# Starting values for seven groups of cross-engine semaphores, with every wait on them raised by one, and one ScalarE wait dropped

A Trainium2 kernel in raw Bass, reviewed for correctness before it was run.

## The reference

~~~python
import numpy as np
import jax
import jax.numpy as jnp
def _softmax(x, axis=-1):
    return jax.nn.softmax(x, axis=axis)
def _gelu(x):
    return jax.nn.gelu(x, approximate=True)
def _silu(x):
    return jax.nn.silu(x)
def _sigmoid(x):
    return jax.nn.sigmoid(x)
def _layernorm(x, axis=-1, eps=1e-05):
    m = jnp.mean(x, axis=axis, keepdims=True)
    v = jnp.var(x, axis=axis, keepdims=True)
    return (x - m) / jnp.sqrt(v + eps)
def _scatter_add(tgt, idx, src, axis=0):
    return tgt.at[idx].add(src)
def _segment_sum(src, seg, n):
    return jax.ops.segment_sum(src, seg, n)
kernel_name = 'mk_seq_postln_d1_jaxref_r8_bf8295'
def setup_inputs(seed: int=0):
    np.random.seed(seed)
    _w = jnp.asarray
    def _L0_attn_setup():
        import jax, jax.numpy as jnp
        import numpy as np
        B, T, D_MODEL = (2, 256, 256)
        N_HEADS, D_HEAD = (16, 128)
        MAX_SEQ_LEN = 256
        LOGIT_SOFTCAP = 50.0
        EPS = 1e-06
        def precompute_rope(dim, max_seq_len, theta=10000.0):
            freqs = 1.0 / theta ** (np.arange(0, dim, 2, dtype=np.float32) / dim)
            t = np.arange(max_seq_len, dtype=np.float32)
            angles = np.outer(t, freqs)
            return (jnp.asarray(np.cos(angles)), jnp.asarray(np.sin(angles)))
        def rmsnorm(x, w):
            return x * jax.lax.rsqrt(jnp.mean(x * x, axis=-1, keepdims=True) + EPS) * w
        def apply_rope(x, cos, sin):
            n = x.shape[1]
            x1, x2 = (x[..., ::2], x[..., 1::2])
            c = cos[:n][None, :, None, :]
            s = sin[:n][None, :, None, :]
            out = jnp.stack([x1 * c - x2 * s, x1 * s + x2 * c], axis=-1)
            return out.reshape(x.shape)
        key = jax.random.key(seed)
        ks = jax.random.split(key, 6)
        x = jax.random.normal(ks[0], (B, T, D_MODEL), dtype=jnp.float32)
        wq = 0.02 * jax.random.normal(ks[1], (N_HEADS * D_HEAD, D_MODEL), dtype=jnp.float32)
        wk = 0.02 * jax.random.normal(ks[2], (N_HEADS * D_HEAD, D_MODEL), dtype=jnp.float32)
        wv = 0.02 * jax.random.normal(ks[3], (N_HEADS * D_HEAD, D_MODEL), dtype=jnp.float32)
        wo = 0.02 * jax.random.normal(ks[4], (D_MODEL, N_HEADS * D_HEAD), dtype=jnp.float32)
        q_norm_w = jnp.ones((D_HEAD,), dtype=jnp.float32)
        k_norm_w = jnp.ones((D_HEAD,), dtype=jnp.float32)
        rope_cos, rope_sin = precompute_rope(D_HEAD, MAX_SEQ_LEN)
        return {'x': x, 'wq': wq, 'wk': wk, 'wv': wv, 'wo': wo, 'q_norm_w': q_norm_w, 'k_norm_w': k_norm_w, 'rope_cos': rope_cos, 'rope_sin': rope_sin}
    _L0_attn_in = _L0_attn_setup()
    def _L0_ffn_setup():
        import jax, jax.numpy as jnp
        import numpy as np
        B, S, H = (1, 128, 256)
        I = 176
        E = 32
        K = 6
        G = 8
        TG = 3
        NSH = 2
        SCALE = 16.0
        C = 48
        def _moe_forward(x3, gate_w, w_gate_up, w_down, ws_gate_up, ws_down):
            b, s, h = x3.shape
            x = x3.reshape(-1, h)
            T = x.shape[0]
            logits = x @ gate_w.T
            grouped = logits.reshape(T, G, E // G)
            group_scores = jnp.max(grouped, axis=-1)
            _, group_idx = jax.lax.top_k(group_scores, TG)
            group_keep = jnp.zeros((T, G), bool).at[jnp.arange(T)[:, None], group_idx].set(True)
            masked = jnp.where(group_keep[..., None], grouped, 0.0)
            scores = masked.reshape(T, E)
            probs = jax.nn.softmax(scores.astype(jnp.float32), axis=-1)
            topk_w, topk_idx = jax.lax.top_k(probs, K)
            topk_w = topk_w * SCALE
            flat_e = topk_idx.reshape(-1)
            tok_idx = jnp.repeat(jnp.arange(T), K)
            oh = jax.nn.one_hot(flat_e, E, dtype=jnp.int32)
            pos = jnp.take_along_axis(jnp.cumsum(oh, axis=0) - 1, flat_e[:, None], axis=1)[:, 0]
            valid = pos < C
            slot = jnp.where(valid, flat_e * C + pos, E * C)
            buf = jnp.zeros((E * C + 1, h), x.dtype).at[slot].set(x[tok_idx])
            xb = buf[:E * C].reshape(E, C, h)
            gu = jnp.einsum('ech,ehf->ecf', xb, w_gate_up)
            g, u = jnp.split(gu, 2, axis=-1)
            act = jax.nn.silu(g) * u
            yb = jnp.einsum('eci,eih->ech', act, w_down)
            yflat = jnp.concatenate([yb.reshape(E * C, h), jnp.zeros((1, h), yb.dtype)], axis=0)
            y_pairs = yflat[slot].reshape(T, K, h)
            out = jnp.einsum('tk,tkh->th', topk_w.astype(x.dtype), y_pairs)
            gu_s = x @ ws_gate_up
            gs, us = jnp.split(gu_s, 2, axis=-1)
            out = out + jax.nn.silu(gs) * us @ ws_down
            return out.reshape(b, s, h)
        key = jax.random.key(seed)
        ks = jax.random.split(key, 6)
        s = 0.02
        return {'hidden_states': jax.random.normal(ks[0], (B, S, H), jnp.float32), 'gate_w': jax.random.normal(ks[1], (E, H), jnp.float32) * s, 'w_gate_up': jax.random.normal(ks[2], (E, H, 2 * I), jnp.float32) * s, 'w_down': jax.random.normal(ks[3], (E, I, H), jnp.float32) * s, 'ws_gate_up': jax.random.normal(ks[4], (H, 2 * I * NSH), jnp.float32) * s, 'ws_down': jax.random.normal(ks[5], (I * NSH, H), jnp.float32) * s}
    _L0_ffn_in = _L0_ffn_setup()
    _d = {'L0_attn_x': _L0_attn_in['x'], 'L0_attn_wq': _L0_attn_in['wq'], 'L0_attn_wk': _L0_attn_in['wk'], 'L0_attn_wv': _L0_attn_in['wv'], 'L0_attn_wo': _L0_attn_in['wo'], 'L0_attn_q_norm_w': _L0_attn_in['q_norm_w'], 'L0_attn_k_norm_w': _L0_attn_in['k_norm_w'], 'L0_attn_rope_cos': _L0_attn_in['rope_cos'], 'L0_attn_rope_sin': _L0_attn_in['rope_sin'], 'L0_ffn_gate_w': _L0_ffn_in['gate_w'], 'L0_ffn_w_gate_up': _L0_ffn_in['w_gate_up'], 'L0_ffn_w_down': _L0_ffn_in['w_down'], 'L0_ffn_ws_gate_up': _L0_ffn_in['ws_gate_up'], 'L0_ffn_ws_down': _L0_ffn_in['ws_down']}
    _x0 = _d['L0_attn_x']
    _d['L0_attn_x'] = jax.random.normal(jax.random.fold_in(jax.random.key(seed), 1), (2, 1024, 256), dtype=_x0.dtype)
    del _x0
    return _d
def reference(L0_attn_x, L0_attn_wq, L0_attn_wk, L0_attn_wv, L0_attn_wo, L0_attn_q_norm_w, L0_attn_k_norm_w, L0_attn_rope_cos, L0_attn_rope_sin, L0_ffn_gate_w, L0_ffn_w_gate_up, L0_ffn_w_down, L0_ffn_ws_gate_up, L0_ffn_ws_down):
    def _L0_attn_ref(x, wq, wk, wv, wo, q_norm_w, k_norm_w, rope_cos, rope_sin):
        import jax, jax.numpy as jnp
        import numpy as np
        B, T, D_MODEL = (2, 256, 256)
        N_HEADS, D_HEAD = (16, 128)
        MAX_SEQ_LEN = 256
        LOGIT_SOFTCAP = 50.0
        EPS = 1e-06
        def precompute_rope(dim, max_seq_len, theta=10000.0):
            freqs = 1.0 / theta ** (np.arange(0, dim, 2, dtype=np.float32) / dim)
            t = np.arange(max_seq_len, dtype=np.float32)
            angles = np.outer(t, freqs)
            return (jnp.asarray(np.cos(angles)), jnp.asarray(np.sin(angles)))
        def rmsnorm(x, w):
            return x * jax.lax.rsqrt(jnp.mean(x * x, axis=-1, keepdims=True) + EPS) * w
        def apply_rope(x, cos, sin):
            n = x.shape[1]
            x1, x2 = (x[..., ::2], x[..., 1::2])
            c = cos[:n][None, :, None, :]
            s = sin[:n][None, :, None, :]
            out = jnp.stack([x1 * c - x2 * s, x1 * s + x2 * c], axis=-1)
            return out.reshape(x.shape)
        Bx, Tx, _ = x.shape
        scale = D_HEAD ** (-0.5)
        q = (x @ wq.T).reshape(Bx, Tx, N_HEADS, D_HEAD).transpose(0, 2, 1, 3)
        k = (x @ wk.T).reshape(Bx, Tx, N_HEADS, D_HEAD).transpose(0, 2, 1, 3)
        v = (x @ wv.T).reshape(Bx, Tx, N_HEADS, D_HEAD).transpose(0, 2, 1, 3)
        q = rmsnorm(q, q_norm_w)
        k = rmsnorm(k, k_norm_w)
        q = apply_rope(q, rope_cos, rope_sin)
        k = apply_rope(k, rope_cos, rope_sin)
        scores = jnp.einsum('bhtd,bhsd->bhts', q, k) * scale
        scores = LOGIT_SOFTCAP * jnp.tanh(scores / LOGIT_SOFTCAP)
        mask = jnp.triu(jnp.ones((Tx, Tx), dtype=bool), k=1)
        scores = jnp.where(mask[None, None], -jnp.inf, scores)
        attn = jax.nn.softmax(scores, axis=-1)
        out = jnp.einsum('bhts,bhsd->bhtd', attn, v)
        out = out.transpose(0, 2, 1, 3).reshape(Bx, Tx, N_HEADS * D_HEAD)
        return out @ wo.T
    def _L0_ffn_ref(hidden_states, gate_w, w_gate_up, w_down, ws_gate_up, ws_down):
        import jax, jax.numpy as jnp
        import numpy as np
        B, S, H = (1, 128, 256)
        I = 176
        E = 32
        K = 6
        G = 8
        TG = 3
        NSH = 2
        SCALE = 16.0
        C = 48
        def _moe_forward(x3, gate_w, w_gate_up, w_down, ws_gate_up, ws_down):
            b, s, h = x3.shape
            x = x3.reshape(-1, h)
            T = x.shape[0]
            logits = x @ gate_w.T
            grouped = logits.reshape(T, G, E // G)
            group_scores = jnp.max(grouped, axis=-1)
            _, group_idx = jax.lax.top_k(group_scores, TG)
            group_keep = jnp.zeros((T, G), bool).at[jnp.arange(T)[:, None], group_idx].set(True)
            masked = jnp.where(group_keep[..., None], grouped, 0.0)
            scores = masked.reshape(T, E)
            probs = jax.nn.softmax(scores.astype(jnp.float32), axis=-1)
            topk_w, topk_idx = jax.lax.top_k(probs, K)
            topk_w = topk_w * SCALE
            flat_e = topk_idx.reshape(-1)
            tok_idx = jnp.repeat(jnp.arange(T), K)
            oh = jax.nn.one_hot(flat_e, E, dtype=jnp.int32)
            pos = jnp.take_along_axis(jnp.cumsum(oh, axis=0) - 1, flat_e[:, None], axis=1)[:, 0]
            valid = pos < C
            slot = jnp.where(valid, flat_e * C + pos, E * C)
            buf = jnp.zeros((E * C + 1, h), x.dtype).at[slot].set(x[tok_idx])
            xb = buf[:E * C].reshape(E, C, h)
            gu = jnp.einsum('ech,ehf->ecf', xb, w_gate_up)
            g, u = jnp.split(gu, 2, axis=-1)
            act = jax.nn.silu(g) * u
            yb = jnp.einsum('eci,eih->ech', act, w_down)
            yflat = jnp.concatenate([yb.reshape(E * C, h), jnp.zeros((1, h), yb.dtype)], axis=0)
            y_pairs = yflat[slot].reshape(T, K, h)
            out = jnp.einsum('tk,tkh->th', topk_w.astype(x.dtype), y_pairs)
            gu_s = x @ ws_gate_up
            gs, us = jnp.split(gu_s, 2, axis=-1)
            out = out + jax.nn.silu(gs) * us @ ws_down
            return out.reshape(b, s, h)
        return _moe_forward(hidden_states, gate_w, w_gate_up, w_down, ws_gate_up, ws_down)
    x = L0_attn_x
    x = _layernorm(x + _L0_attn_ref(x, L0_attn_wq, L0_attn_wk, L0_attn_wv, L0_attn_wo, L0_attn_q_norm_w, L0_attn_k_norm_w, L0_attn_rope_cos, L0_attn_rope_sin), axis=-1)
    x = _layernorm(x + _L0_ffn_ref(x, L0_ffn_gate_w, L0_ffn_w_gate_up, L0_ffn_w_down, L0_ffn_ws_gate_up, L0_ffn_ws_down), axis=-1)
    return x
_drawn_inputs = setup_inputs
def setup_inputs(seed=0):
    import zlib
    import numpy as np
    out = dict(_drawn_inputs(seed))
    spreads = {'L0_attn_q_norm_w': (1.0, 0.6), 'L0_attn_k_norm_w': (1.0, 0.6)}
    factors = {'L0_attn_rope_cos': 3.655,
     'L0_attn_rope_sin': 3.084,
     'L0_ffn_gate_w': 3.182,
     'L0_ffn_ws_gate_up': 2.844,
     'L0_ffn_ws_down': 2.852}
    for name, (base, spread) in spreads.items():
        noise = np.random.default_rng([zlib.crc32(name.encode()), seed]).standard_normal(out[name].shape)
        drawn = base * np.exp(spread * noise) if base else spread * noise
        out[name] = jnp.asarray(drawn.astype(out[name].dtype))
    for name, factor in factors.items():
        out[name] = (out[name] * factor).astype(out[name].dtype)
    return out
~~~

## The kernel before

This version passed the check below.

Parts that the change does not touch are left out, as marked.

~~~python
import numpy as np
import concourse.bass as bass
from concourse import mybir
from concourse.alu_op_type import AluOpType as ALU
from contextlib import ExitStack
F32 = mybir.dt.float32
BF16 = mybir.dt.bfloat16
I32 = mybir.dt.int32
ACT = mybir.ActivationFunctionType
AX = mybir.AxisListType.X
P = 128
B, T, D = 2, 1024, 256
H, DH = 16, 128
N = B * T
NT = N // P
TT = T // P
KC = D // P
CAP = 50.0
RMS_EPS, LN_EPS = 1e-6, 1e-5
E, G, TOPG, TOPK, C = 32, 8, 3, 6, 48
EG = E // G
FI = 176
FH = FI // 2
SI = 2 * FI
SFC = [(0, 128), (128, 128), (256, 96)]
ROUTE_SCALE = 16.0
SLOTS = E * C
SC = SLOTS // P
EB = 8
ECH = EB * C // P
NEG = -3.0e38
POS = 3.0e38
POFF = [sum(T - P * i for i in range(j)) for j in range(TT)]
PLEN = sum(T - P * i for i in range(TT))
SHARED_UNITS = N // 512 * len(SFC)
SHARED_FIRST = 6
UNITS = 24
PROJ = [0, 7]
SSQ = [6, 13]
SUMS = [14, 19]
OUTP = [15, 20]
PJ = 6
def block_kernel(nc, x, xT_d, wqkv_d, wo_d, qn, kn, cos_d, sin_d, gw_d, wgu_d, wd_d, wsgu_d, wsd_d, out):
    rq_d = nc.dram_tensor("rq_rows", (B, T), F32, kind="Internal").ap()
    x1_d = nc.dram_tensor("x1_rows", (N, D), F32, kind="Internal").ap()
    ctx = ExitStack()
    with ctx:
        def sb(name, shape, dt=F32):
            return ctx.enter_context(nc.sbuf_tensor(name, shape, dt))
        def sem(name):
            return ctx.enter_context(nc.semaphore(name))
        yacc = sb("yacc", [P, NT, D])
        ones = sb("ones", [P, 1])
        zero = sb("zero", [P, 1])
        wgu = sb("wgu", [P, EB, KC, 2 * FI])
        wd = sb("wd", [FH, EB, 2, D])
        REGION = 32100
        region = sb("region", [P, REGION])
# ... lines 59 to 102 left out
        actE = part(4 * 2 * C).rearrange("p (r k c) -> p r k c", r=4, k=2)
        at[0] = max(at[0], sh0 + NT * SLOTS // 2)
        rt = [xg0]
        def early(w):
# ... lines 107 to 124 left out
        NI = 3 * E + 4
# ... lines 126 to 145 left out
        ps = ctx.enter_context(nc.psum_tensor("ps", [P, 8, 512], F32))
        x_in, xT_in = sem("x_in"), sem("xT_in")
        small_in, w_in, wo_in = sem("small_in"), sem("w_in"), sem("wo_in")
        consts, g_done, gcur_done = sem("consts"), sem("g_done"), sem("gcur_done")
        pj_done, pj_free = sem("pj_done"), sem("pj_free")
        sq_done, r_done, rq_out, rqB_in = sem("sq_done"), sem("r_done"), sem("rq_out"), sem("rqB_in")
        qhat_done, s_ready, tanh_done = sem("qhat_done"), sem("s_ready"), sem("tanh_done")
        exp_done, mask_done, pacc_done = sem("exp_done"), sem("mask_done"), sem("pacc_done")
        o_ready, o_evac = sem("o_ready"), sem("o_evac")
        dstep = sem("dstep")
        var1, rln1 = sem("var1"), sem("rln1")
# ... lines 157 to 163 left out
        xg_in = [sem(f"xg_in{q}") for q in range(3)]
        ew_in = [sem(f"ew_in{k}") for k in range(EB)]
        egu_done, esil_done, eact_done = sem("egu_done"), sem("esil_done"), sem("eact_done")
        ey_done, ey_evac = sem("ey_done"), sem("ey_evac")
        yb_in = [sem(f"yb_in{k}") for k in range(4)]
        oht_done, comb_done, comb_free = sem("oht_done"), sem("comb_done"), sem("comb_free")
        yw_done, var2, rln2, norm_done, out_done = sem("yw_done"), sem("var2"), sem("rln2"), sem("norm_done"), sem("out_done")
# ... lines 171 to 181 left out
                out_.append((r - lo, r % P, r // P, n))
                r += n
            return out_
        @block.sync
        def _(sp):
            sp.dma_start(xT, xT_d.rearrange("(c p) n -> p c n", p=P)).then_inc(xT_in, 16)
            sp.dma_start(wqkv, wqkv_d[0]).then_inc(w_in, 16)
            sp.dma_start(gtmp[:, 0, :], cos_d).then_inc(small_in, 16)
            sp.dma_start(gtmp[:, 1, :], sin_d).then_inc(small_in, 16)
            sp.dma_start(nrm[:, 0, :], qn).then_inc(small_in, 16)
            sp.dma_start(nrm[:, 1, :], kn).then_inc(small_in, 16)
            sp.dma_start(wo, wo_d[0]).then_inc(wo_in, 16)
            sp.dma_start(yacc[:, :, :], x_v).then_inc(x_in, 16)
            for k in range(EB):
                sp.dma_start(wgu[:, k], wgu_v[k]).then_inc(ew_in[k], 16)
                sp.dma_start(wd[:, k], wd_v[k]).then_inc(ew_in[k], 16)
            def rq_broadcast(h, b):
                sp.wait_ge(r_done, h * B + b + 1)
                sp.dma_start(rq_d[b].rearrange("(p j) -> p j", p=P), rstd[b][:, 0:TT]).then_inc(rq_out, 16)
                sp.wait_ge(rq_out, h * (16 * B) + 16 * (b + 1))
                sp.dma_start(rqB[b], rq_d[b:b + 1, :].to_broadcast([P, T])).then_inc(rqB_in, 16)
            with sp.Fori(0, H - 1) as h:
                rq_broadcast(h, 0)
                rq_broadcast(h, 1)
                sp.dma_start(wqkv, wqkv_d[bass.ds(h + 1, 1)].rearrange("o p m c d -> p (o m) c d")).then_inc(w_in, 16)
                sp.wait_ge(pj_done, h * UNITS + UNITS)
                sp.dma_start(wo, wo_d[bass.ds(h + 1, 1)].rearrange("o p n -> p (o n)")).then_inc(wo_in, 16)
            rq_broadcast(H - 1, 0)
            rq_broadcast(H - 1, 1)
            sp.wait_ge(pj_free, H * UNITS)
            sp.dma_start(gwT, gw_d.rearrange("(c p) e -> p c e", p=P)).then_inc(moe_in, 16)
            sp.dma_start(wsgu, wsgu_d.rearrange("(c p) f -> p c f", p=P)).then_inc(moe_in, 16)
            for c, (f0, fn) in enumerate(SFC):
                sp.dma_start(wsd[0:fn, c, :], wsd_d[f0:f0 + fn, :]).then_inc(moe_in, 16)
            sp.wait_ge(norm_done, 1)
            sp.dma_start(x1_v, yacc[:, :, :]).then_inc(x1_out, 16)
            with sp.Fori(0, E // EB - 1) as g:
                for k in range(EB):
                    sp.wait_ge(ey_done, g * EB + k + 1)
                    sp.dma_start(wgu[:, k], wgu_v[bass.ds(g * EB + (EB + k), 1)].rearrange("o p c f -> p (o c) f")).then_inc(ew_in[k], 16)
                    sp.dma_start(wd[:, k], wd_v[bass.ds(g * EB + (EB + k), 1)].rearrange("o p c n -> p (o c) n")).then_inc(ew_in[k], 16)
            sp.wait_ge(out_done, 16 * NT)
        @block.tensor
        def _(pe):
            mm = nc.tensor.matmul
            pe.wait_ge(xT_in, 16)
            pe.wait_ge(consts, 2)
            with pe.Fori(0, H) as h:
                def unit(k):
                    pe.wait_ge(pj_free, h * UNITS + max(k - 1, 0))
                    return ps[:, PJ + k % 2, :]
                def project(b):
                    k = PROJ[b]
                    for m in (0, 1):
                        for half in range(2):
                            bank = unit(k)
                            t0 = b * T + 512 * half
                            for c in range(KC):
                                last = mm(bank, wqkv[:, m, c, :], xT[:, c, t0:t0 + 512], start=c == 0, stop=c == KC - 1)
                            last.then_inc(pj_done, 1)
                            k += 1
                    for half in range(2):
                        bank = unit(k)
                        for j in range(4):
                            t0 = b * T + 512 * half + P * j
                            for c in range(KC):
                                last = mm(bank[:, P * j:P * j + P], xT[:, c, t0:t0 + P], wqkv[:, 2, c, :],
                                          start=c == 0, stop=c == KC - 1)
                        last.then_inc(pj_done, 1)
                        k += 1
                def sums_of_squares(b):
                    bank = unit(SSQ[b])
                    pe.wait_ge(sq_done, h * (2 * B) + 2 * (b + 1))
                    for j in range(TT):
                        mm(bank[:, j:j + 1], qsq.rearrange("d (p j) -> d j p", j=TT)[:, j, :], ones[:, 0:1], start=True, stop=True)
                    for j in range(TT):
                        last = mm(bank[:, TT + j:TT + j + 1], ksq[:, P * j:P * j + P], ones[:, 0:1], start=True, stop=True)
                    last.then_inc(pj_done, 1)
                def scores(b, j):
                    pe.wait_ge(tanh_done, h * (B * TT) + max(b * TT + j - 1, 0))
                    buf = ps[:, 2 * (j % 2):2 * (j % 2) + 2, :].rearrange("p k n -> p (k n)")
                    for t0, t1 in ([(P * j, 512), (512, T)] if j < 4 else [(P * j, T)]):
                        last = mm(buf[:, t0:t1], kT[b][:, P * j:P * j + P], qhat[b][:, t0:t1], start=True, stop=True)
                    last.then_inc(s_ready, 1)
                def values(b, j):
                    if j == 0:
                        pe.wait_ge(o_evac, h * B + b)
                    pe.wait_ge(mask_done, h * (B * TT) + b * TT + j + 1)
                    o = ps[:, 4:6, :].rearrange("p k n -> p (k n)")
                    for t0, t1 in ([(P * j, 512), (512, T)] if j < 4 else [(P * j, T)]):
                        o0 = POFF[j] + t0 - P * j
                        last = mm(o[:, t0:t1], vS[b][:, j, :], probs[b][:, o0:o0 + t1 - t0],
                                  start=j == 0, stop=(j == 3 and t1 == 512) or j == TT - 1)
                    if j == TT - 1:
                        last.then_inc(o_ready, 1)
                def finish(b):
                    bank = unit(SUMS[b])
                    pe.wait_ge(pacc_done, h * (B * TT) + (b + 1) * TT)
                    for j in range(TT):
                        last = mm(bank[:, j:j + 1], pacc[b][:, P * j:P * j + P], ones[:, 0:1], start=True, stop=True)
                    last.then_inc(pj_done, 1)
                    pe.wait_ge(o_evac, h * B + b + 1)
                    for u in range(4):
                        bank = unit(OUTP[b] + u)
                        for s in range(2):
                            last = mm(bank[:, D * s:D * s + D], oT[b][:, P * (2 * u + s):P * (2 * u + s) + P], wo, start=True, stop=True)
                        last.then_inc(pj_done, 1)
                pe.wait_ge(w_in, h * 16 + 16)
                project(0)
                sums_of_squares(0)
                project(1)
                sums_of_squares(1)
                for b in range(B):
                    pe.wait_ge(qhat_done, h * B + b + 1)
                    for j in range(TT):
                        scores(b, j)
                        if j >= 2:
                            values(b, j - 2)
                        if b == 1 and j == 2:
                            pe.wait_ge(wo_in, h * 16 + 16)
                            finish(0)
                    values(b, TT - 2)
                    values(b, TT - 1)
                finish(1)
            def rot(n):
                if n >= 2:
                    pe.wait_ge(rot_free, n - 1)
                return ps[:, n % 2, :]
            pe.wait_ge(norm_done, 1)
            pe.wait_ge(moe_in, 16 * 5)
            for n in range(2 * KC * 2 * 2 // 2):
                i0, c = 4 * (n // KC), n % KC
                bank = rot(n)
                for s in range(4):
                    last = nc.tensor.transpose(bank[:, P * s:P * s + P], yacc[:, i0 + s, P * c:P * c + P], ident[:, :])
                last.then_inc(rot_done, 1)
            for i in range(NT):
                pe.wait_ge(rot_free, 2 * (i // 4) + 2)
                for c in range(KC):
                    last = mm(ps[:, 2, E * i:E * i + E], x1T[:, c, P * i:P * i + P], gwT[:, c, :], start=c == 0, stop=c == KC - 1)
            last.then_inc(logit_done, 1)
            def shared_up(n):
                tc, (f0, fn) = n // 3, SFC[n % 3]
# ... lines 325 to 334 left out
            for i in range(NT):
                last = mm(ps[:, 3, E * i:E * i + E], tri[:, :], sel[:, i, :], start=True, stop=i == 0)
                if i:
                    last = mm(ps[:, 3, E * i:E * i + E], onesb[:, :], selcum[:, i - 1, :], start=False, stop=True)
            last.then_inc(pos_done, 1)
            for n in range(SHARED_FIRST, SHARED_UNITS):
                shared_up(n)
            n = 8
            pe.wait_ge(onehot_done, 1)
            for q in range(3):
                bank = rot(n)
                for s in range(4):
                    m = 4 * q + s
                    for i in range(NT):
                        last = mm(bank[:, NI * s:NI * s + NI], onehot[:, i, P * m:P * m + P], info[:, i, :], start=i == 0, stop=i == NT - 1)
                last.then_inc(rot_done, 1)
                n += 1
            for q in range(3):
                pe.wait_ge(xg_in[q], 16 * 4)
                for c in range(KC):
                    bank = rot(n)
                    for s in range(4):
                        last = nc.tensor.transpose(bank[:, P * s:P * s + P], xg[:, 4 * q + s, P * c:P * c + P], ident[:, :])
                    last.then_inc(rot_done, 1)
                    n += 1
            pe.wait_ge(rot_free, n)
            pe.wait_ge(act_done, 12)
            with pe.Fori(0, E // EB) as g:
                def expert_down(k):
                    pe.wait_ge(eact_done, g * EB + k + 1)
                    pe.wait_ge(ey_evac, g * EB + max(k - 1, 0))
                    for u in range(2):
                        last = mm(ps[0:C, 6 + k % 2, 0:D], actE[0:FH, k % 4, u, :], wd[:, k, u, :], start=u == 0, stop=u == 1)
                    last.then_inc(ey_done, 1)
                for k in range(EB):
                    pe.wait_ge(ew_in[k], g * 32 + 32)
                    pe.wait_ge(eact_done, g * EB + max(k - 1, 0))
                    for f in range(4):
                        for c in range(KC):
                            last = mm(ps[0:FH, 4 + k % 2, C * f:C * f + C], wgu[:, k, c, FH * f:FH * f + FH],
                                      xbT[:, c, bass.ds(g * (EB * C) + k * C, C)], start=c == 0, stop=c == KC - 1)
                    last.then_inc(egu_done, 1)
                    if k:
                        expert_down(k - 1)
                expert_down(EB - 1)
            pe.wait_ge(yw_done, 1)
            for i in range(NT):
                if i >= 2:
                    pe.wait_ge(comb_free, i - 1)
                bank = ps[:, 2 + i % 2, 0:D]
                for c, (f0, fn) in enumerate(SFC):
                    mm(bank, actS[0:fn, c, P * i:P * i + P], wsd[0:fn, c, :], start=c == 0, stop=False)
                pe.wait_ge(oht_done, i + 1)
                for m in range(SC):
                    last = mm(bank, ohT[i % 2][:, m, :], ybuf[:, m, :], start=False, stop=m == SC - 1)
                last.then_inc(comb_done, 1)
        @block.scalar
        def _(act):
            with act.Fori(0, H) as h:
                def square(b, m):
                    act.wait_ge(pj_free, h * UNITS + PROJ[b] + 2 * (m + 1))
                    if b == 0:
                        act.wait_ge(pj_done, h * UNITS)
                    else:
                        act.wait_ge(pj_done, h * UNITS + SSQ[0] + 1)
                    nc.scalar.activation((qsq, ksq)[m], (qraw, kT)[m][b], ACT.Square).then_inc(sq_done, 1)
                def tanh(b, j):
                    act.wait_ge(s_ready, h * (B * TT) + b * TT + j + 1)
                    act.wait_ge(r_done, h * B + b + 1)
                    buf = ps[:, 2 * (j % 2):2 * (j % 2) + 2, :].rearrange("p k n -> p (k n)")
                    nc.scalar.activation(probs[b][:, POFF[j]:POFF[j] + T - P * j], buf[:, P * j:T], ACT.Tanh,
                                         scale=rstd[b][:, TT + j:TT + j + 1]).then_inc(tanh_done, 1)
                def exp(b, j):
                    act.wait_ge(tanh_done, h * (B * TT) + b * TT + j + 1)
                    pj = probs[b][:, POFF[j]:POFF[j] + T - P * j]
                    nc.scalar.activation(pj, pj, ACT.Exp, scale=CAP).then_inc(exp_done, 1)
                for b in range(B):
                    square(b, 0)
                    square(b, 1)
                for b in range(B):
                    for j in range(TT):
                        tanh(b, j)
                        if j:
                            exp(b, j - 1)
                    exp(b, TT - 1)
            def shared_silu(n):
                fn = SFC[n % 3][1]
                act.wait_ge(gu_done, n + 1)
                if n >= 2:
                    act.wait_ge(act_done, n - 1)
                nc.scalar.activation(sil[n % 2][0:fn, :], ps[0:fn, 4 + 2 * (n % 2), :], ACT.Silu).then_inc(sil_done, 1)
            for n in range(4):
                shared_silu(n)
            act.wait_ge(diff_done, 1)
            nc.scalar.activation(wts[:, :, :], wts[:, :, :], ACT.Exp).then_inc(e_done, 1)
            for n in range(4, SHARED_UNITS):
                shared_silu(n)
            with act.Fori(0, E // EB) as g:
                for k in range(EB):
                    act.wait_ge(egu_done, g * EB + k + 1)
                    nc.scalar.activation(silE[0:FH, k % 4].rearrange("p k c -> p (k c)"), ps[0:FH, 4 + k % 2, 0:2 * C],
                                         ACT.Silu).then_inc(esil_done, 1)
                    act.wait_ge(ey_done, g * EB + k + 1)
                    act.wait_ge(yb_in[k % 4], g * YB_TURN[k % 4] + YB_BEFORE[k])
                    nc.scalar.activation(ye[0:C, k % 4, :], ps[0:C, 6 + k % 2, 0:D], ACT.Copy).then_inc(ey_evac, 1)
                    act.wait_ge(ey_evac, g * EB + k + 1)
                    for r0, p0, ch, rows in expert_pieces(k):
                        act.dma_start(ybuf[p0:p0 + rows, bass.ds(g * ECH + ch, 1), :].rearrange("p o d -> p (o d)"),
                                      ye[r0:r0 + rows, k % 4, :]).then_inc(yb_in[k % 4], 16)
            for i in range(NT):
                act.wait_ge(norm_done, 2 + i)
                act.dma_start(out_v[:, i, :], yacc[:, i, :]).then_inc(out_done, 16)
        @block.gpsimd
        def _(pool):
            nc.gpsimd.memset(ones[:, :], 1.0).then_inc(consts, 1)
            nc.gpsimd.memset(mhalf[:, :], -0.5).then_inc(consts, 1)
            nc.gpsimd.memset(causal[:, :], 1.0).then_inc(consts, 1)
            pool.wait_ge(consts, 3)
            nc.gpsimd.affine_select(out=causal[:, :], in_=causal[:, :], compare_op=ALU.is_ge, fill=0.0, base=0,
                                    pattern=[[1, P]], channel_multiplier=-1).then_inc(consts, 1)
            pool.wait_ge(consts, 4)
            pool.wait_ge(g_done, 5)
            with pool.Fori(0, H) as h:
                pool.wait_ge(qhat_done, h * B)
                nc.gpsimd.tensor_copy(gcur, ghead[:, bass.ds(h, 1)]).then_inc(gcur_done, 1)
                for b in range(B):
                    pool.wait_ge(pj_free, h * UNITS + SSQ[b] + 1)
                    nc.gpsimd.tensor_tensor(rstd[b], var[b], mhalf[:, :], ALU.pow).then_inc(r_done, 1)
                for b in range(B):
                    for j in range(TT):
                        pool.wait_ge(exp_done, h * (B * TT) + b * TT + j + 1)
                        diag = probs[b][:, POFF[j]:POFF[j] + P]
                        nc.gpsimd.tensor_tensor(diag, diag, causal[:, :], ALU.mult).then_inc(mask_done, 1)
            nc.gpsimd.memset(ident[:, :], 0.0).then_inc(consts, 1)
            nc.gpsimd.memset(tri[:, :], 1.0).then_inc(consts, 1)
            nc.gpsimd.memset(onesb[:, :], 1.0).then_inc(consts, 1)
            nc.gpsimd.memset(emask[:, :, :], 1.0).then_inc(consts, 1)
            nc.gpsimd.iota(iota48[:, :], pattern=[[1, C]], base=0, channel_multiplier=0,
                           allow_small_or_imprecise_dtypes=True).then_inc(consts, 1)
            nc.gpsimd.iota(iota128[:, :], pattern=[[1, P]], base=0, channel_multiplier=0,
                           allow_small_or_imprecise_dtypes=True).then_inc(consts, 1)
            nc.gpsimd.iota(info[:, :, 3 * E:3 * E + 1], pattern=[[0, NT], [0, 1]], base=0, channel_multiplier=1,
                           allow_small_or_imprecise_dtypes=True).then_inc(consts, 1)
            nc.gpsimd.iota(info[:, :, 3 * E + 1:3 * E + 2], pattern=[[1, NT], [0, 1]], base=0, channel_multiplier=0,
                           allow_small_or_imprecise_dtypes=True).then_inc(consts, 1)
            nc.gpsimd.memset(info[:, :, 3 * E + 2:3 * E + 4], 1.0).then_inc(consts, 1)
            pool.wait_ge(consts, 13)
            nc.gpsimd.affine_select(out=ident[:, :], in_=ident[:, :], compare_op=ALU.not_equal, fill=1.0, base=0,
                                    pattern=[[1, P]], channel_multiplier=-1).then_inc(consts, 1)
            nc.gpsimd.affine_select(out=tri[:, :], in_=tri[:, :], compare_op=ALU.is_gt, fill=0.0, base=0,
                                    pattern=[[1, P]], channel_multiplier=-1).then_inc(consts, 1)
            nc.gpsimd.affine_select(out=emask[:, :, :], in_=emask[:, :, :], compare_op=ALU.is_ge, fill=0.0, base=0,
                                    pattern=[[P, SC], [-C, E]], channel_multiplier=1).then_inc(consts, 1)
            pool.wait_ge(consts, 16)
            nc.gpsimd.affine_select(out=emask[:, :, :], in_=emask[:, :, :], compare_op=ALU.is_gt, fill=0.0, base=C,
                                    pattern=[[-P, SC], [C, E]], channel_multiplier=-1).then_inc(consts, 1)
            pool.wait_ge(var1, 1)
            nc.gpsimd.tensor_tensor(lnr[:, :], lnv[:, :], mhalf[:, 0:NT], ALU.pow).then_inc(rln1, 1)
            pool.wait_ge(tok_done, 1)
            pool.wait_ge(x1_out, 16)
            for m in range(SC):
                nc.gpsimd.indirect_dma_start(xg[:, m, :], None, x1_d, bass.IndirectOffsetOnAxis(ap=toki[:, m:m + 1], axis=0)).then_inc(xg_in[m // 4], 16)
            for i in range(NT):
                pool.wait_ge(var2, i + 1)
                nc.gpsimd.tensor_tensor(lnr[:, i:i + 1], lnv[:, i:i + 1], mhalf[:, 0:1], ALU.pow).then_inc(rln2, 1)
        @block.vector
        def _(dve):
            v = nc.vector
            dve.wait_ge(small_in, 64)
            v.tensor_tensor(gtmp[:, 2, :], gtmp[:, 0, :], gtmp[:, 0, :], ALU.mult).then_inc(g_done, 1)
            v.tensor_tensor(gtmp[:, 3, :], gtmp[:, 1, :], gtmp[:, 1, :], ALU.mult).then_inc(g_done, 1)
            v.tensor_tensor(nrm[:, 2, :], nrm[:, 0, :], nrm[:, 1, :], ALU.mult).then_inc(g_done, 1)
            dve.wait_ge(g_done, 3)
            v.tensor_tensor(gtmp[:, 2, :], gtmp[:, 2, :], gtmp[:, 3, :], ALU.add).then_inc(g_done, 1)
            dve.wait_ge(g_done, 4)
            v.tensor_scalar(ghead, gtmp[:, 2, :], nrm[:, 2, :], DH ** -0.5 / CAP, ALU.mult, ALU.mult).then_inc(g_done, 1)
            dve.wait_ge(x_in, 16)
            with dve.Fori(0, H) as h:
                def unit(k):
                    dve.wait_ge(pj_done, h * UNITS + k + 1)
                    return ps[:, PJ + k % 2, :]
                def projected(b):
                    k = PROJ[b]
                    for dst in (qraw[b], kT[b], vS[b].rearrange("p j d -> p (j d)")):
                        for half in range(2):
                            bank = unit(k)
                            v.tensor_copy(dst[:, 512 * half:512 * half + 512], bank).then_inc(pj_free, 1)
                            k += 1
                def mean_square(b):
                    bank = unit(SSQ[b])
                    v.tensor_scalar(var[b], bank[:, 0:2 * TT], 1.0 / DH, RMS_EPS, ALU.mult, ALU.add).then_inc(pj_free, 1)
                def scale_queries(b):
                    dve.wait_ge(rqB_in, h * (16 * B) + 16 * (b + 1))
                    dve.wait_ge(gcur_done, h + 1)
                    v.scalar_tensor_tensor(qhat[b], qraw[b], gcur, rqB[b], ALU.mult, ALU.mult).then_inc(qhat_done, 1)
                def add_probs(b, j):
                    dve.wait_ge(mask_done, h * (B * TT) + b * TT + j + 1)
                    pj = probs[b][:, POFF[j]:POFF[j] + T - P * j]
                    if j == 0:
                        v.tensor_copy(pacc[b], pj).then_inc(pacc_done, 1)
                    else:
                        dve.wait_ge(pacc_done, h * (B * TT) + b * TT + j)
                        v.tensor_tensor(pacc[b][:, P * j:T], pacc[b][:, P * j:T], pj, ALU.add).then_inc(pacc_done, 1)
                def take_output(b):
                    dve.wait_ge(o_ready, h * B + b + 1)
                    v.tensor_copy(oT[b], ps[:, 4:6, :].rearrange("p k n -> p (k n)")).then_inc(o_evac, 1)
                def finish(b):
                    bank = unit(SUMS[b])
                    v.reciprocal(rsum[b], bank[:, 0:TT]).then_inc(pj_free, 1)
                    dve.wait_ge(pj_free, h * UNITS + SUMS[b] + 1)
                    for u in range(4):
                        bank = unit(OUTP[b] + u)
                        for s in range(2):
                            i = 2 * u + s
                            y = yacc[:, b * TT + i, :]
                            last = v.scalar_tensor_tensor(y, bank[:, D * s:D * s + D], rsum[b][:, i:i + 1], y, ALU.mult, ALU.add)
                        last.then_inc(pj_free, 1)
                projected(0)
                mean_square(0)
                projected(1)
                scale_queries(0)
                mean_square(1)
                for j in range(TT):
                    add_probs(0, j)
                    if j == 3:
                        scale_queries(1)
                take_output(0)
                add_probs(1, 0)
                add_probs(1, 1)
                finish(0)
                for j in range(2, TT):
                    add_probs(1, j)
                take_output(1)
                finish(1)
            steps = [0]
            def step(ins):
                steps[0] += 1
                ins.then_inc(dstep, 1)
            def settle():
                dve.wait_ge(dstep, steps[0])
            dve.wait_ge(pj_free, H * UNITS)
            for i in range(NT):
                step(v.bn_stats(stats[:, i, :], yacc[:, i, :]))
            settle()
            for i in range(NT):
                step(v.bn_aggr(mv[:, i, :], stats[:, i, :]))
            settle()
            v.tensor_scalar(lnv[:, :], mv[:, :, 1], LN_EPS, None, ALU.add).then_inc(var1, 1)
            dve.wait_ge(rln1, 1)
            for i in range(NT):
                ins = v.tensor_scalar(yacc[:, i, :], yacc[:, i, :], mv[:, i, 0:1], lnr[:, i:i + 1], ALU.subtract, ALU.mult)
            ins.then_inc(norm_done, 1)
            n = 0
            for n in range(8):
                i0, c = 4 * (n // KC), n % KC
                dve.wait_ge(rot_done, n + 1)
                v.tensor_copy(x1T[:, c, P * i0:P * i0 + 512], ps[:, n % 2, :]).then_inc(rot_free, 1)
            def shared_act(n):
                c, fn = n % 3, SFC[n % 3][1]
                tc = n // 3
                dve.wait_ge(sil_done, n + 1)
                v.tensor_tensor(actS[0:fn, c, 512 * tc:512 * tc + 512], sil[n % 2][0:fn, :],
                                ps[0:fn, 5 + 2 * (n % 2), :], ALU.mult).then_inc(act_done, 1)
            dve.wait_ge(consts, 17)
            dve.wait_ge(logit_done, 1)
            step(v.tensor_copy(lg[:, :, :].rearrange("p i e -> p (i e)"), ps[:, 2, :]))
            step(v.memset(grp[:, :, G:G + 5], NEG))
            step(v.memset(mk[:, :, E:E + 2], NEG))
            settle()
            step(v.tensor_reduce(grp[:, :, 0:G], lg[:, :, :].rearrange("p i (g e) -> p i g e", e=EG), AX, ALU.max))
            settle()
            for i in range(NT):
                step(v.max(t8[:, i, :], grp[:, i, 0:G]))
            shared_act(0)
            settle()
# ... lines 610 to 624 left out
            for i in range(NT):
                step(v.max(m8[:, i, :], mk[:, i, 0:E]))
            settle()
            v.tensor_tensor(wts[:, :, :], mk[:, :, 0:E], m8[:, :, 0:1].to_broadcast([P, NT, E]), ALU.subtract).then_inc(diff_done, 1)
# ... lines 629 to 679 left out
                v.tensor_copy(slot[:, 4 * q:4 * q + 4, :].rearrange("p m n -> p (m n)"), ps[:, (8 + q) % 2, 0:4 * NI]).then_inc(rot_free, 1)
            dve.wait_ge(rot_free, 11)
            step(v.scalar_tensor_tensor(tokr[:, 0, :], slot[:, :, 3 * E + 1], float(P), slot[:, :, 3 * E], ALU.mult, ALU.add))
            settle()
            step(v.tensor_tensor(tokr[:, 1, :], tokr[:, 0, :], slot[:, :, 3 * E + 2], ALU.add))
            v.tensor_copy(toki[:, :], tokr[:, 0, :]).then_inc(tok_done, 1)
            settle()
            step(v.tensor_scalar(tok[:, :], tokr[:, 1, :], -1.0, None, ALU.add))
            for part_ in range(3):
                dst = wsl if part_ == 0 else wsl
                if part_ == 0:
                    step(v.tensor_tensor(wsl[:, :, :], slot[:, :, 0:E], slot[:, :, E:2 * E], ALU.add))
                elif part_ == 1:
                    step(v.tensor_tensor(wsl[:, :, :], wsl[:, :, :], slot[:, :, 2 * E:3 * E], ALU.add))
                else:
                    step(v.tensor_tensor(wsl[:, :, :], wsl[:, :, :], emask[:, :, :], ALU.mult))
                settle()
            step(v.tensor_reduce(wslot[:, :], wsl[:, :, :], AX, ALU.add))
            settle()
            for n in range(6):
                q, c = n // KC, n % KC
                dve.wait_ge(rot_done, 11 + n + 1)
                v.tensor_copy(xbT[:, c, 512 * q:512 * q + 512], ps[:, (11 + n) % 2, :]).then_inc(rot_free, 1)
            with dve.Fori(0, E // EB) as g:
                for k in range(EB):
                    dve.wait_ge(esil_done, g * EB + k + 1)
                    v.tensor_tensor(actE[0:FH, k % 4].rearrange("p k c -> p (k c)"), silE[0:FH, k % 4].rearrange("p k c -> p (k c)"),
                                    ps[0:FH, 4 + k % 2, 2 * C:4 * C], ALU.mult).then_inc(eact_done, 1)
            for s in range(4):
                dve.wait_ge(yb_in[s], YB_TURN[s] * (E // EB))
            for m in range(SC):
                ins = v.tensor_scalar(ybuf[:, m, :], ybuf[:, m, :], wslot[:, m:m + 1], None, ALU.mult)
            ins.then_inc(yw_done, 1)
            def back_to_tokens(i):
                if i >= 2:
                    dve.wait_ge(comb_done, i - 1)
                step(v.tensor_scalar(tokc[:, i, :], tok[:, :], -float(P * i), None, ALU.add))
                settle()
                v.tensor_tensor(ohT[i % 2], tokc[:, i, :].unsqueeze(2).to_broadcast([P, SC, P]),
                                iota128[:, :].unsqueeze(1).to_broadcast([P, SC, P]), ALU.is_equal).then_inc(oht_done, 1)
            back_to_tokens(0)
            for i in range(NT):
                if i + 1 < NT:
                    back_to_tokens(i + 1)
                dve.wait_ge(comb_done, i + 1)
                v.tensor_tensor(yacc[:, i, :], yacc[:, i, :], ps[:, 2 + i % 2, 0:D], ALU.add).then_inc(comb_free, 1)
                dve.wait_ge(comb_free, i + 1)
                step(v.bn_stats(stats[:, i, :], yacc[:, i, :]))
                settle()
                step(v.bn_aggr(mv[:, i, :], stats[:, i, :]))
                settle()
                v.tensor_scalar(lnv[:, i:i + 1], mv[:, i, 1:2], LN_EPS, None, ALU.add).then_inc(var2, 1)
                if i:
                    dve.wait_ge(rln2, i)
                    v.tensor_scalar(yacc[:, i - 1, :], yacc[:, i - 1, :], mv[:, i - 1, 0:1], lnr[:, i - 1:i], ALU.subtract, ALU.mult).then_inc(norm_done, 1)
            dve.wait_ge(rln2, NT)
            v.tensor_scalar(yacc[:, NT - 1, :], yacc[:, NT - 1, :], mv[:, NT - 1, 0:1], lnr[:, NT - 1:NT], ALU.subtract, ALU.mult).then_inc(norm_done, 1)
def _yb_counts():
    turn, at_ = [0] * 4, []
    for k in range(EB):
        pieces = 1 + ((k * C) // P != ((k + 1) * C - 1) // P)
        at_.append(turn[k % 4])
        turn[k % 4] += 16 * pieces
    return turn, at_
YB_TURN, YB_BEFORE = _yb_counts()
def kernel(**inputs):
# ... lines 746 to 764 left out
    for name, arr in arrays.items():
        arr = np.ascontiguousarray(arr)
        feed[f"in_{name}"] = arr
        args.append(nc.dram_tensor(f"in_{name}", arr.shape, mybir.dt.from_np(arr.dtype), kind="ExternalInput").ap())
    args.append(nc.dram_tensor("out_0", (N, D), F32, kind="ExternalOutput").ap())
# ... lines 770 to 773 left out
~~~

## The change

The change removes waits whose first-trip target is zero. DVE adds one to `pj_free`, `o_evac`, `qhat_done` and `eact_done`, and ACT adds one to `tanh_done`, `ey_evac` and the four `yb_in`, before either engine does any work. Every wait on these semaphores is raised by one, so "the buffer starts free" becomes a real increment that the waiter observes. The ScalarE wait on `pj_done` for batch 0 goes away because the wait on `pj_free` already implies it.

~~~diff
--- before.py
+++ after.py
@@ -207,9 +207,9 @@
                 sp.wait_ge(pj_done, h * UNITS + UNITS)
                 sp.dma_start(wo, wo_d[bass.ds(h + 1, 1)].rearrange("o p n -> p (o n)")).then_inc(wo_in, 16)
             rq_broadcast(H - 1, 0)
             rq_broadcast(H - 1, 1)
-            sp.wait_ge(pj_free, H * UNITS)
+            sp.wait_ge(pj_free, H * UNITS + 1)
             sp.dma_start(gwT, gw_d.rearrange("(c p) e -> p c e", p=P)).then_inc(moe_in, 16)
             sp.dma_start(wsgu, wsgu_d.rearrange("(c p) f -> p c f", p=P)).then_inc(moe_in, 16)
             for c, (f0, fn) in enumerate(SFC):
                 sp.dma_start(wsd[0:fn, c, :], wsd_d[f0:f0 + fn, :]).then_inc(moe_in, 16)
@@ -227,9 +227,9 @@
             pe.wait_ge(xT_in, 16)
             pe.wait_ge(consts, 2)
             with pe.Fori(0, H) as h:
                 def unit(k):
-                    pe.wait_ge(pj_free, h * UNITS + max(k - 1, 0))
+                    pe.wait_ge(pj_free, h * UNITS + max(k - 1, 0) + 1)
                     return ps[:, PJ + k % 2, :]
                 def project(b):
                     k = PROJ[b]
                     for m in (0, 1):
@@ -257,16 +257,16 @@
                     for j in range(TT):
                         last = mm(bank[:, TT + j:TT + j + 1], ksq[:, P * j:P * j + P], ones[:, 0:1], start=True, stop=True)
                     last.then_inc(pj_done, 1)
                 def scores(b, j):
-                    pe.wait_ge(tanh_done, h * (B * TT) + max(b * TT + j - 1, 0))
+                    pe.wait_ge(tanh_done, h * (B * TT) + max(b * TT + j - 1, 0) + 1)
                     buf = ps[:, 2 * (j % 2):2 * (j % 2) + 2, :].rearrange("p k n -> p (k n)")
                     for t0, t1 in ([(P * j, 512), (512, T)] if j < 4 else [(P * j, T)]):
                         last = mm(buf[:, t0:t1], kT[b][:, P * j:P * j + P], qhat[b][:, t0:t1], start=True, stop=True)
                     last.then_inc(s_ready, 1)
                 def values(b, j):
                     if j == 0:
-                        pe.wait_ge(o_evac, h * B + b)
+                        pe.wait_ge(o_evac, h * B + b + 1)
                     pe.wait_ge(mask_done, h * (B * TT) + b * TT + j + 1)
                     o = ps[:, 4:6, :].rearrange("p k n -> p (k n)")
                     for t0, t1 in ([(P * j, 512), (512, T)] if j < 4 else [(P * j, T)]):
                         o0 = POFF[j] + t0 - P * j
@@ -279,9 +279,9 @@
                     pe.wait_ge(pacc_done, h * (B * TT) + (b + 1) * TT)
                     for j in range(TT):
                         last = mm(bank[:, j:j + 1], pacc[b][:, P * j:P * j + P], ones[:, 0:1], start=True, stop=True)
                     last.then_inc(pj_done, 1)
-                    pe.wait_ge(o_evac, h * B + b + 1)
+                    pe.wait_ge(o_evac, h * B + b + 2)
                     for u in range(4):
                         bank = unit(OUTP[b] + u)
                         for s in range(2):
                             last = mm(bank[:, D * s:D * s + D], oT[b][:, P * (2 * u + s):P * (2 * u + s) + P], wo, start=True, stop=True)
@@ -291,9 +291,9 @@
                 sums_of_squares(0)
                 project(1)
                 sums_of_squares(1)
                 for b in range(B):
-                    pe.wait_ge(qhat_done, h * B + b + 1)
+                    pe.wait_ge(qhat_done, h * B + b + 2)
                     for j in range(TT):
                         scores(b, j)
                         if j >= 2:
                             values(b, j - 2)
@@ -360,16 +360,16 @@
             pe.wait_ge(rot_free, n)
             pe.wait_ge(act_done, 12)
             with pe.Fori(0, E // EB) as g:
                 def expert_down(k):
-                    pe.wait_ge(eact_done, g * EB + k + 1)
-                    pe.wait_ge(ey_evac, g * EB + max(k - 1, 0))
+                    pe.wait_ge(eact_done, g * EB + k + 2)
+                    pe.wait_ge(ey_evac, g * EB + max(k - 1, 0) + 1)
                     for u in range(2):
                         last = mm(ps[0:C, 6 + k % 2, 0:D], actE[0:FH, k % 4, u, :], wd[:, k, u, :], start=u == 0, stop=u == 1)
                     last.then_inc(ey_done, 1)
                 for k in range(EB):
                     pe.wait_ge(ew_in[k], g * 32 + 32)
-                    pe.wait_ge(eact_done, g * EB + max(k - 1, 0))
+                    pe.wait_ge(eact_done, g * EB + max(k - 1, 0) + 1)
                     for f in range(4):
                         for c in range(KC):
                             last = mm(ps[0:FH, 4 + k % 2, C * f:C * f + C], wgu[:, k, c, FH * f:FH * f + FH],
                                       xbT[:, c, bass.ds(g * (EB * C) + k * C, C)], start=c == 0, stop=c == KC - 1)
@@ -389,14 +389,14 @@
                     last = mm(bank, ohT[i % 2][:, m, :], ybuf[:, m, :], start=False, stop=m == SC - 1)
                 last.then_inc(comb_done, 1)
         @block.scalar
         def _(act):
+            for first in (tanh_done, ey_evac, *yb_in):
+                act.sem_inc(first, 1)
             with act.Fori(0, H) as h:
                 def square(b, m):
-                    act.wait_ge(pj_free, h * UNITS + PROJ[b] + 2 * (m + 1))
-                    if b == 0:
-                        act.wait_ge(pj_done, h * UNITS)
-                    else:
+                    act.wait_ge(pj_free, h * UNITS + PROJ[b] + 2 * (m + 1) + 1)
+                    if b == 1:
                         act.wait_ge(pj_done, h * UNITS + SSQ[0] + 1)
                     nc.scalar.activation((qsq, ksq)[m], (qraw, kT)[m][b], ACT.Square).then_inc(sq_done, 1)
                 def tanh(b, j):
                     act.wait_ge(s_ready, h * (B * TT) + b * TT + j + 1)
@@ -404,9 +404,9 @@
                     buf = ps[:, 2 * (j % 2):2 * (j % 2) + 2, :].rearrange("p k n -> p (k n)")
                     nc.scalar.activation(probs[b][:, POFF[j]:POFF[j] + T - P * j], buf[:, P * j:T], ACT.Tanh,
                                          scale=rstd[b][:, TT + j:TT + j + 1]).then_inc(tanh_done, 1)
                 def exp(b, j):
-                    act.wait_ge(tanh_done, h * (B * TT) + b * TT + j + 1)
+                    act.wait_ge(tanh_done, h * (B * TT) + b * TT + j + 2)
                     pj = probs[b][:, POFF[j]:POFF[j] + T - P * j]
                     nc.scalar.activation(pj, pj, ACT.Exp, scale=CAP).then_inc(exp_done, 1)
                 for b in range(B):
                     square(b, 0)
@@ -434,11 +434,11 @@
                     act.wait_ge(egu_done, g * EB + k + 1)
                     nc.scalar.activation(silE[0:FH, k % 4].rearrange("p k c -> p (k c)"), ps[0:FH, 4 + k % 2, 0:2 * C],
                                          ACT.Silu).then_inc(esil_done, 1)
                     act.wait_ge(ey_done, g * EB + k + 1)
-                    act.wait_ge(yb_in[k % 4], g * YB_TURN[k % 4] + YB_BEFORE[k])
+                    act.wait_ge(yb_in[k % 4], g * YB_TURN[k % 4] + YB_BEFORE[k] + 1)
                     nc.scalar.activation(ye[0:C, k % 4, :], ps[0:C, 6 + k % 2, 0:D], ACT.Copy).then_inc(ey_evac, 1)
-                    act.wait_ge(ey_evac, g * EB + k + 1)
+                    act.wait_ge(ey_evac, g * EB + k + 2)
                     for r0, p0, ch, rows in expert_pieces(k):
                         act.dma_start(ybuf[p0:p0 + rows, bass.ds(g * ECH + ch, 1), :].rearrange("p o d -> p (o d)"),
                                       ye[r0:r0 + rows, k % 4, :]).then_inc(yb_in[k % 4], 16)
             for i in range(NT):
@@ -454,12 +454,12 @@
                                     pattern=[[1, P]], channel_multiplier=-1).then_inc(consts, 1)
             pool.wait_ge(consts, 4)
             pool.wait_ge(g_done, 5)
             with pool.Fori(0, H) as h:
-                pool.wait_ge(qhat_done, h * B)
+                pool.wait_ge(qhat_done, h * B + 1)
                 nc.gpsimd.tensor_copy(gcur, ghead[:, bass.ds(h, 1)]).then_inc(gcur_done, 1)
                 for b in range(B):
-                    pool.wait_ge(pj_free, h * UNITS + SSQ[b] + 1)
+                    pool.wait_ge(pj_free, h * UNITS + SSQ[b] + 2)
                     nc.gpsimd.tensor_tensor(rstd[b], var[b], mhalf[:, :], ALU.pow).then_inc(r_done, 1)
                 for b in range(B):
                     for j in range(TT):
                         pool.wait_ge(exp_done, h * (B * TT) + b * TT + j + 1)
@@ -499,8 +499,10 @@
                 nc.gpsimd.tensor_tensor(lnr[:, i:i + 1], lnv[:, i:i + 1], mhalf[:, 0:1], ALU.pow).then_inc(rln2, 1)
         @block.vector
         def _(dve):
             v = nc.vector
+            for first in (pj_free, o_evac, qhat_done, eact_done):
+                dve.sem_inc(first, 1)
             dve.wait_ge(small_in, 64)
             v.tensor_tensor(gtmp[:, 2, :], gtmp[:, 0, :], gtmp[:, 0, :], ALU.mult).then_inc(g_done, 1)
             v.tensor_tensor(gtmp[:, 3, :], gtmp[:, 1, :], gtmp[:, 1, :], ALU.mult).then_inc(g_done, 1)
             v.tensor_tensor(nrm[:, 2, :], nrm[:, 0, :], nrm[:, 1, :], ALU.mult).then_inc(g_done, 1)
@@ -540,9 +542,9 @@
                     v.tensor_copy(oT[b], ps[:, 4:6, :].rearrange("p k n -> p (k n)")).then_inc(o_evac, 1)
                 def finish(b):
                     bank = unit(SUMS[b])
                     v.reciprocal(rsum[b], bank[:, 0:TT]).then_inc(pj_free, 1)
-                    dve.wait_ge(pj_free, h * UNITS + SUMS[b] + 1)
+                    dve.wait_ge(pj_free, h * UNITS + SUMS[b] + 2)
                     for u in range(4):
                         bank = unit(OUTP[b] + u)
                         for s in range(2):
                             i = 2 * u + s
@@ -571,9 +573,9 @@
                 steps[0] += 1
                 ins.then_inc(dstep, 1)
             def settle():
                 dve.wait_ge(dstep, steps[0])
-            dve.wait_ge(pj_free, H * UNITS)
+            dve.wait_ge(pj_free, H * UNITS + 1)
             for i in range(NT):
                 step(v.bn_stats(stats[:, i, :], yacc[:, i, :]))
             settle()
             for i in range(NT):
@@ -705,9 +707,9 @@
                     dve.wait_ge(esil_done, g * EB + k + 1)
                     v.tensor_tensor(actE[0:FH, k % 4].rearrange("p k c -> p (k c)"), silE[0:FH, k % 4].rearrange("p k c -> p (k c)"),
                                     ps[0:FH, 4 + k % 2, 2 * C:4 * C], ALU.mult).then_inc(eact_done, 1)
             for s in range(4):
-                dve.wait_ge(yb_in[s], YB_TURN[s] * (E // EB))
+                dve.wait_ge(yb_in[s], YB_TURN[s] * (E // EB) + 1)
             for m in range(SC):
                 ins = v.tensor_scalar(ybuf[:, m, :], ybuf[:, m, :], wslot[:, m:m + 1], None, ALU.mult)
             ins.then_inc(yw_done, 1)
             def back_to_tokens(i):
~~~

## The check

The check is the build for the chip, then a run in the instruction-level simulator with its race detector on. The run must end, and the outputs must be finite and agree with the reference within bounds. The ways it can end:

A. it passes
B. a data race: two accesses to the same memory (SBUF, PSUM or DRAM) that nothing orders, a PSUM bank conflict among them
C. a semaphore race: a wait that different increments can meet, or an increment or clear that is not ordered with a wait and can change what the wait sees
D. deadlock or hang: instructions wait on each other for ever, whether the build finds the cycle, the simulator stops, or the run times out
E. NaN or inf turns up in an output or on the way
F. wrong values: finite, but they differ from the reference by more than the check allows
G. a read of memory that was never written or still holds another tile's data, or an access out of bounds
H. the build refuses the kernel: no space, an operand or instruction that the hardware rules do not allow, or a check of the builder such as low-precision accumulation
I. the chip stops the program with an error

## The review, before the run

The main risk is a wait left at its old value, which would release one event early, or a wait raised too far, which would hang. Each primed semaphore is counted below.

**`pj_free`** (prime 1, then 24 per head).
- PE `unit(k)` waits for `h * UNITS + max(k - 1, 0) + 1`, so units up to k-2 are evacuated before bank `PJ + k % 2` is reused.
- ACT `square` asks for `PROJ[b] + 2 * (m + 1) + 1`. Pool asks for `SSQ[b] + 2`, and DVE `finish` asks for `SUMS[b] + 2`.
- SP and DVE end on `H * UNITS + 1` = 385, which equals 1 + 16*24.

**`tanh_done`** (16 per head). `scores` adds 1. `exp(b, j)` waits for `+ j + 2`, which is its own tanh. At b=0, j=0, h=1 the wait is 17, meaning all 16 of head 0.

**`o_evac`**. `values(b, 0)` waits for `h * B + b + 1`, so the previous output has been taken. `finish` waits for `+ 2`, so this one has been taken.

**`qhat_done`**. `scores` waits for `h * B + b + 2`. Pool's `gcur` overwrite waits for `h * B + 1`, so both `scale_queries` of the previous head are done.

**`eact_done`, `ey_evac`** (8 per trip, 4 trips). `expert_down(k)` needs `k + 2`. The up projection needs `max(k - 1, 0) + 1`, so bank `4 + k % 2` is free from k-2. The ACT store waits for `ey_evac` at `k + 2`, which is its own copy.

**`yb_in`**. Experts 2 and 5 need two pieces, so `YB_TURN` is 32, 48, 48, 32. ACT waits for `YB_BEFORE[k] + 1` and DVE for 129, 193, 193, 129. Each target equals the prime plus every increment issued so far, so no partial DMA completion can stand in for another.

**Deadlock.** The primes are the first instructions of ACT and DVE and depend on nothing, so the first-trip waits at 1 are always met.

**Order of prime against later increments.**
- PE's wait for the prime of `pj_free` precedes the first `pj_done`, which DVE needs before its first copy.
- The same chain holds through `s_ready`, `o_ready`, `gcur_done`, `egu_done` and `ey_done`.
- For `yb_in`, ACT waits for the prime before issuing the first DMA on that semaphore.
- Each of these semaphores except `yb_in` is incremented from a single engine, with the prime before any of that engine's work, so counts are not ambiguous here; for `yb_in` each target equals the prime plus every increment issued so far.

**The removed wait.**
- `square(0, m)` overwrites `qsq` or `ksq`, last read by PE in `sums_of_squares(1)` of head h-1.
- ACT now relies on `pj_free >= h * 24 + 2 * (m + 1) + 1`, so DVE has copied at least units 0 and 1 of head h.
- Those copies waited for `pj_done >= h * 24 + 2`, which includes unit 13 of head h-1.
- By the Trainium skill, "TensorE: Matmul & The Clock Gate", matmuls finish in program order, so the reads are complete.
- For b=1 the direct wait on `SSQ[0] + 1` remains. The kernel already relies on transitive order, for example `qraw` reuse through `sq_done` and `pj_done`.

**Least trust.**
- `act.sem_inc(first, 1)` on `yb_in` mixes a unit increment with DMA increments of 16. The Trainium skill, "DMA: Bandwidth & Descriptors", advises a dedicated semaphore that is zero at first DMA use and waits in multiples of 16.
- The arithmetic is sound here, because each DMA still adds 16 and all targets shift by 1. A builder or simulator that enforced the convention would refuse it.
- The existence and form of `sem_inc` is the other unknown.

**Safe by inspection.** Buffers, shapes, access patterns, dtypes and arithmetic are untouched. No visible wait on a primed semaphore keeps its old target. The omitted lines are unchanged and appear to cover allocation, shared experts and routing, where these semaphores have no evident role.

Chances: A 0.82, B 0.03, C 0.05, D 0.03, E 0.005, F 0.01, G 0.005, H 0.045, I 0.005.

Forecast: A

## The result

The version passed the check.

## Which parts matter

Each of these was run through the same check:

- the change without its part at lines 261 to 283 (from `pe.wait_ge(tanh_done, h * (B * TT) + max(b * TT + j - 1, 0))`) of the kernel before: failed with a data race ("PsumBankConflict: PSUM bank conflict (core 0): Activation READ(ps) and the earlier PE WRITE(ps) both use PSUM bank 0, partitions 0-31, and nothing orders them: the earlier instruction is PE instruction #85 and engine Activation is only synchronized with PE instructions through #82. Two engines may not access one 2048-byte PSUM bank within the same 32-partition quadrant at the same time, reads included and whether or not their bytes overlap (here partitions 0-127 on PE and 0-127 on Activation): the bank is one single-ported RAM per partition and the hardw")
- the change without its part at lines 295 to 371 (from `pe.wait_ge(qhat_done, h * B + b + 1)`) of the kernel before: failed with a data race ("RaceCondition: Single-core race (core 0) / READ(region) without proper synchronization with prior op WRITE(region) which is DVE instruction #19, but this READ is only synchronized with DVE instructions through #17. / Prior Instruction I-2191 : DVE TensorScalarPtr wait:S[gcur_done]>=R[DVE_tmp_2188] out=[dt.float32@region_set+18432:[[32100, 128], [1, 1024]]] in=[dt.float32@region_set+16384:[[32100, 128], [1, 1024]], dt.float32@region_set+30816:[[32100, 128], [1, 1]], dt.float32@region_set+24576:[[32100, 128], [1, 1024]]] op0=AluOpType.mult reverse0=False o")
- the change without its part at lines 438 to 503 (from `act.wait_ge(yb_in[k % 4], g * YB_TURN[k % 4] + YB_BEFORE[k])`) of the kernel before: deadlocked ("DeadlockException: Deadlock detected! / simulate(): machine quiescent with 24 timeline(s) still parked — deadlock: /   core 0 I-1538: parked on SemWait { wait: SyncWait { sync_type: semaphore, id: 109, ant_name: Some("pj_free"), wait_mode: sem_ge_reg, wait_value: None, wait_reg: Some("Activation_tmp_1535") }, receive_overhead_ns: 8 }")

## Why

The change keeps one identity for every primed semaphore: count now = count before + 1, and target now = target before + 1. Each wait therefore releases on the same event as before, except that a wait whose target was zero now releases on the prime. The full version passed with the race detector on, and three runs with one part undone show what a broken half does.

**`tanh_done`.** ACT adds the prime in `for first in (tanh_done, ey_evac, *yb_in)`.
- `scores(b, j)` waits for `h * (B * TT) + max(b * TT + j - 1, 0) + 1`. In head 0, `scores(0, 2)` needs 2: the prime and `tanh(0, 0)`, the last reader of the bank pair it overwrites.
- Undoing lines 261 to 283 returns that target to 1, which the prime alone meets.
- The tool's numbers fit. Each `project` has 24 matmuls and each `sums_of_squares` 16, so 80 come first. `scores(0, 0)` is #81–82, `scores(0, 1)` is #83–84, and #85 opens `scores(0, 2)`, which writes bank 0.
- `tanh(0, 0)` waits for `s_ready` at 1, so it is "only synchronized with PE instructions through #82". Its read of bank 0 and #85 are then unordered.

**`qhat_done`.** The wait before `scores` is `pe.wait_ge(qhat_done, h * B + b + 2)`, the prime and `scale_queries(b)`.
- Undoing lines 295 to 371 returns the target to 1 for b=0, h=0, so the prime releases PE before `qhat` is written.
- DVE has 5 setup instructions, 6 copies, one `mean_square` and 6 more copies, so `scale_queries(0)` is #19, the write the tool names.
- PE's last earlier wait on `pj_free`, in `unit(13)`, needs 13: the prime plus 12 evacuations, which is DVE #17. The printed text does not name the reading engine, but #17 fits PE.

**The DVE primes.** Undoing lines 438 to 503 removes `for first in (pj_free, o_evac, qhat_done, eact_done)` and keeps PE's raised waits.
- On PE, `unit(0)` waits for `pj_free` at 1 and stands before the first matmul that increments `pj_done`.
- On DVE, the first `unit(0)` waits for `pj_done` at 1 and stands before the first copy that increments `pj_free`.
- PE waits for DVE's copy and DVE waits for PE's matmul. The ACT timeline in the message, parked on `pj_free`, is held by the same cycle.
- In the passing version the primes stand first in the DVE program and depend on nothing.

**`yb_in`.** Here +1 mixes with DMA increments of 16. ACT waits for `YB_BEFORE[k] + 1` plus whole turns, and DVE for `YB_TURN[s] * (E // EB) + 1`, giving 129, 193, 193, 129. Each target is the prime plus every increment issued so far, so a partly finished DMA cannot meet it.

**The dropped wait.** `square(0, m)` still needs `pj_free` at `h * UNITS + 2 * (m + 1) + 1`. That implies DVE copied unit 1 of this head, which needed `pj_done` at `h * UNITS + 2`. All 24 PE units of the previous head, including its reads of `qsq` and `ksq`, come before that.

**Not settled.** The runs undo groups of lines, and each message shows only one failure. The `o_evac` waits in the first group, the expert waits in the second and the ACT and Pool shifts in the third were not isolated. Undoing the ACT primes, the `exp` target or the final `pj_free` waits: not run.

## On a chip

The pass leaves open how a chip takes a unit `sem_inc` on `yb_in`, which DMAs then raise by 16. The Trainium skill, "DMA: Bandwidth & Descriptors", asks for a dedicated semaphore that is 0 at first DMA use and is waited on in multiples of 16. That the shifted totals still mean "all landed" rests on the code's arithmetic; no chip run is shown.

## The review in hindsight

The forecast was right. Two checks decided it: the semaphore-by-semaphore count, closed by "No visible wait on a primed semaphore keeps its old target", and the placement step, "The primes are the first instructions of ACT and DVE and depend on nothing". The three runs break exactly these two properties: the first two leave old targets against a primed count, and the third leaves raised targets without the prime.

The path for the removed wait, from `pj_free` through DVE's copies to `pj_done`, was worked out with numbers, and the full version's pass agrees with it.

One sentence in the `tanh_done` paragraph is loose about which wait it means. After describing `exp(b, j)` it says "At b=0, j=0, h=1 the wait is 17, meaning all 16 of head 0". The value 17 is the target in `scores`; `exp` waits for 16 + 2 = 18 there. The conclusion does not depend on it.

Its least-trusted place, the unit increment on the DMA semaphores, was accepted by the build and the simulator.

## What to carry to other kernels

When a semaphore gets a starting value, list every wait on it in every engine and check that each target rose by the same amount. A target left behind can release one event early and show up as a data race, as in the `tanh_done` and `qhat_done` runs. Raised targets without the starting increment deadlock when the waiter stands before the work that leads to the first ordinary increment, so check that nothing the starting increment stands behind needs it; here it comes first in its engine and depends on nothing. For a semaphore that DMAs raise, the pass does not show that a non-zero start is sound on a chip.
